# A change to a kernel

A Trainium2 kernel in raw Bass. Each change is traced through the code before it is run; then its result is given, and at the end why.

## The inputs

From the reference program:

~~~python
kernel_name = 'mk_adj_preln_d4_adj_r2_5eb3d2'
~~~

The reference program's inputs, by name, type and shape:

~~~text
x: float32 [64, 128, 64]
adj: float32 [64, 128, 128]
nodemask: bool [64, 128]
L0_gnn_W1: float32 [64, 128]
L0_gnn_b1: float32 [128]
L0_gnn_W2: float32 [128, 64]
L0_gnn_b2: float32 [64]
L1_gnn_att_W: float32 [128, 1]
L1_gnn_att_b: float32 [1]
L2_gnn_W_pre: float32 [128, 64]
L2_gnn_b_pre: float32 [64]
L2_gnn_W_post: float32 [832, 64]
L2_gnn_b_post: float32 [64]
L3_gnn_W0: float32 [64, 128]
L3_gnn_b0: float32 [128]
L3_gnn_W1: float32 [128, 128]
L3_gnn_b1: float32 [128]
L3_gnn_W2: float32 [128, 128]
L3_gnn_b2: float32 [128]
L3_gnn_Wout: float32 [128, 64]
L3_gnn_bout: float32 [64]
~~~

## The kernel

This version passes the check below. Parts that the changes do not touch are left out, as marked.

~~~python
from contextlib import ExitStack
import concourse.bass as bass
from concourse import mybir
ALU = mybir.AluOpType
ACT = mybir.ActivationFunctionType
F32 = mybir.dt.float32
BF16 = mybir.dt.bfloat16
I32 = mybir.dt.int32
U8 = mybir.dt.uint8
AX = mybir.AxisListType.X
SLOTS = 20
RING = 5
QG = 4
SG = 8
# ... lines 15 to 20 left out
LN_EPS = 1e-5
CLAMP = 1000000.0
AVG_D_LOG = 4.86
NEG_BIG = 1000000000.0
# ... lines 25 to 39 left out
    for layer in reversed(layers):
        rows = [(a, b, a in live, b in live) for a, b in layer if a in live or b in live]
        for a, b, _, _ in rows:
# ... lines 43 to 46 left out
    def __init__(self, eng, sem, per=0, turn=0):
        self.eng, self.sem, self.per, self.turn, self.k = eng, sem, per, turn, 0
# ... lines 49 to 52 left out
    def wait(self, back=0):
        if self.k > back:
            self.eng.wait_ge(self.sem, self.turn * self.per + self.k - back)
    def end(self):
        assert self.per == self.k, (self.per, self.k)
class Turns:
    def __init__(self, sem, per=1):
        self.sem, self.per = sem, per
    def begin(self, eng):
        eng.sem_inc(self.sem, 2 * self.per)
    def wait(self, eng, turn, k=None, behind=0):
        k = self.per if k is None else k
        eng.wait_ge(self.sem, (turn + (2 - behind)) * self.per + k if behind < 2 else turn * self.per + k)
def starts_free(eng, *sems):
    for s in sems:
        eng.sem_inc(s, 1)
def build(nc, x, adj, nodemask, W, out, stop=99):
    B, N, C = x.shape
    assert N == 128 and C == 64 and B % SG == 0
    HID = W["L0_gnn_W1"].shape[1]
    QUADS, SORTS = B // QG, B // SG
    with ExitStack() as ctx:
        def sb(name, shape, dt=F32):
            return ctx.enter_context(nc.sbuf_tensor(name, shape, dt))
        layer_sems = []
        def sem(name):
            layer_sems.append(nc.alloc_semaphore(name=name))
            return layer_sems[-1]
# ... lines 81 to 84 left out
        X = sb("X", [N, B, C])
        H = sb("H", [N, B, C])
        AT = sb("AT", [N, B, N], BF16)
        POS = sb("POS", [N, B, N], BF16)
        PARTS = sb("PARTS", [N, 3, B, C], BF16)
        identf = sb("identf", [N, N])
# ... lines 91 to 96 left out
        mask = sb("mask", [N, B])
# ... lines 98 to 105 left out
        def take(shape, dt=F32):
            size = 1
            for s in shape[1:]:
                size *= s
            words = size if dt == F32 or dt == I32 else size // 2
            a = used[0]
            used[0] += words
            assert used[0] <= ROOM, used[0]
            piece = room[0:shape[0], a:a + words]
            if dt != F32:
                piece = piece.bitcast(dt)
            names = "abcd"[:len(shape) - 1]
            if len(names) > 1:
                piece = piece.rearrange("p (" + " ".join(names) + ") -> p " + " ".join(names),
                                        **{n: s for n, s in zip(names, shape[1:])})
            return piece
        def stage_constants():
            used[0] = 0
            loaded, made, turned = sem("loaded"), sem("made"), sem("turned")
            mrow8, mrow = take([N, N // 4]), take([N, N])
            mrow8 = mrow8.bitcast(U8)
            with nc.psum_tensor("mT", [N, B], F32) as mT, nc.Block() as block:
# ... lines 128 to 274 left out
        centred, squared, var_ready, root_ready, mean_ready, h_ready, norm_step = [
            ctx.enter_context(nc.semaphore(n)) for n in ("centred", "squared", "var", "root", "mean", "h", "norm_step")]
        def stage_norm(n, parts):
            used[0] = 0
            CH = B // 4
# ... lines 280 to 741 left out
            def turns(name, per=1):
                return Turns(sem("pr_" + name), per)
# ... lines 744 to 804 left out
                    def two_quads(q, ahead):
                        add_logs(q, 0)
                        add_logs(q + 1, 1)
                        if ahead:
                            build(q + 2, 0)
                        artanh_over_z(q, 0)
                        artanh_over_z(q + 1, 1)
                        if ahead:
                            build(q + 3, 1)
                        weigh(q, 0)
                        weigh(q + 1, 1)
# ... lines 816 to 820 left out
                    def form(q, u):
                        built.wait(pe, q)
                        for k, t in enumerate(left[u]):
                            if k < 2:
                                copied.wait(pe, q, 4, behind=1)
                            else:
                                copied.wait(pe, q, k - 1)
                            for g in range(QG):
                                mm = nc.tensor.transpose(tp[k % 2][0:R, g, :], t[:, g, 0:R], identf[:])
                            mm.then_inc(turned.sem, 1)
                        copied.wait(pe, q)
                        clamped.wait(pe, q, behind=1)
                        lg.wait(pe, q, 1, behind=2)
                        for k, (o, K) in enumerate(((den, C + 2), (d2, C + 2), (gg[u], C + 3))):
                            for g in range(QG):
                                mm = nc.tensor.matmul(o[:, g, :], turnT[u][k + 1][0:K, g, :], turnT[u][0][0:K, g, :],
                                                      start=True, stop=True)
                            mm.then_inc(formed.sem, 1)
# ... lines 839 to 859 left out
                    def two_quads(q, ahead):
                        for u in range(2):
                            if ahead:
                                form(q + 2 + u, u)
                            turn_weights(q + u, u)
                            sum_neighbours(q + u, u)
# ... lines 866 to 907 left out
                    def two_quads(q, ahead):
                        for part in (logs, roots, artanh_logs):
                            part(q, 0)
                            part(q + 1, 1)
                        for u in range(2):
                            sigmoid(q + u, u)
                            if ahead:
                                copy_columns(q + 2 + u, u)
                            store(q + u, u)
# ... lines 917 to 945 left out
                    def two_quads(q, ahead):
                        for part in (bound, logits):
                            part(q, 0)
                            part(q + 1, 1)
                        for u in range(2):
                            if ahead:
                                clamp(q + 2 + u, u)
                            mask_weights(q + u, u)
# ... lines 954 to 956 left out
        def stage_expmap():
            step_v, pooled, acted = sem("ex_step"), sem("ex_pool"), sem("ex_act")
            cols = [take([N, B]) for _ in range(20)]
            dot, wa, c1, un2, xu, nn, la, th, kk, y2, xy, a1, dn, ca, cb, rn, nr, ff, i1, i2 = cols
            a, u, t, p = [take([N, B, C]) for _ in range(4)]
            S = SUMS[:, :, 0:C]
            bc = [N, B, C]
# ... lines 964 to 1037 left out
        def stage_degrees():
            summed, copied, col, logged = sem("dg_summed"), sem("dg_copied"), sem("dg_col"), sem("dg_logged")
            one, t = take([N, 1]), take([N, B])
            with nc.psum_tensor("dg", [N, B], F32) as dg, nc.Block() as block:
# ... lines 1042 to 1068 left out
        def load_pna():
            loaded = sem("pna_loaded")
            with nc.Block() as block:
                @block.sync
                def _(sp):
# ... lines 1074 to 1082 left out
                    sp.dma_start(bias[:, 2 * C:3 * C], W["L2_gnn_b_post"].partition_broadcast(N)).then_inc(loaded, 16)
                    sp.wait_ge(loaded, 160)
# ... lines 1085 to 1087 left out
        def stage_neighbour_terms():
            staged, turned, turn_copied, formed, q_ready, hi, r1, mid, r2, lo = [sem("nt_" + n) for n in (
                "staged", "turned", "turn_copied", "formed", "q_ready", "hi", "r1", "mid", "r2", "lo")]
            h4, hT, Q, ra, rb = take([N, QG, C]), take([N, 2, N]), take([N, QG, C]), take([N, QG, C]), take([N, QG, C])
            pt = [take([N, QG, C], BF16) for _ in range(2)]
            with ExitStack() as ps:
                tp = ps.enter_context(nc.psum_tensor("nt_tp", [N, 2, N], F32))
# ... lines 1095 to 1097 left out
                def _(pool):
                    with pool.Fori(0, QUADS) as q:
                        quad = bass.ds(q * QG, QG)
                        pool.wait_ge(turned, q + 1)
                        nc.gpsimd.tensor_copy(h4, H[:, quad, :]).then_inc(staged, 1)
                        pool.wait_ge(hi, q + 1)
                        nc.gpsimd.tensor_tensor(ra, Q, pt[0], ALU.subtract).then_inc(r1, 1)
                        pool.wait_ge(mid, q + 1)
                        nc.gpsimd.tensor_tensor(rb, ra, pt[1], ALU.subtract).then_inc(r2, 1)
                @block.tensor
                def _(pe):
                    starts_free(pe, turned)
                    with pe.Fori(0, QUADS) as q:
                        pe.wait_ge(staged, q + 1)
                        pe.wait_ge(turn_copied, q + 1)
# ... lines 1113 to 1115 left out
                        mm.then_inc(turned, 1)
                        pe.wait_ge(turn_copied, q + 2)
                        pe.wait_ge(q_ready, q + 1)
                        for g in range(QG):
                            side = slice((g % 2) * C, (g % 2) * C + C)
                            mm = nc.tensor.matmul(qp[:, g % 2, (g // 2) * C:(g // 2 + 1) * C], hT[side, g // 2, :],
                                                  wcat[side, C:2 * C], start=True, stop=True)
                            mm.then_inc(formed, 1)
                @block.scalar
                def _(act):
                    starts_free(act, turn_copied, q_ready)
                    with act.Fori(0, QUADS) as q:
                        quad = bass.ds(q * QG, QG)
                        act.wait_ge(turned, q + 2)
                        nc.scalar.copy(hT, tp[:]).then_inc(turn_copied, 1)
                        act.wait_ge(formed, q * 4 + 4)
                        act.wait_ge(lo, q + 1)
                        nc.scalar.copy(Q.rearrange("p (a b) c -> p b a c", b=2),
                                       qp[:, :, 0:2 * C].rearrange("p b (a c) -> p b a c", a=2)).then_inc(q_ready, 1)
                        act.wait_ge(q_ready, q + 2)
                        nc.scalar.copy(pt[0], Q).then_inc(hi, 1)
                        act.wait_ge(r1, q + 1)
                        nc.scalar.copy(pt[1], ra).then_inc(mid, 1)
                        act.wait_ge(r2, q + 1)
                        nc.scalar.copy(PARTS[:, 2, quad, :], rb)
                @block.vector
                def _(dve):
                    starts_free(dve, lo)
                    with dve.Fori(0, QUADS) as q:
                        quad = bass.ds(q * QG, QG)
                        dve.wait_ge(hi, q + 1)
                        nc.vector.tensor_copy(PARTS[:, 0, quad, :], pt[0])
                        dve.wait_ge(mid, q + 1)
                        nc.vector.tensor_copy(PARTS[:, 1, quad, :], pt[1]).then_inc(lo, 1)
        def stage_extremes():
# ... lines 1151 to 1158 left out
            with ExitStack() as ps:
                gat = [ps.enter_context(nc.psum_tensor(f"x_gat{b}", [N, SG, C], F32)) for b in range(RING)]
                block = ps.enter_context(nc.Block())
# ... lines 1162 to 1168 left out
                def _(pe):
                    def flip(s, r):
                        k = r % RING
                        pe.wait_ge(maxed, s * SLOTS + r + 1)
                        nc.tensor.matmul(gat[k][:], twice, pad[:, r, bass.ds(s * SG, SG)].unsqueeze(2).broadcast_to([N, SG, C]),
# ... lines 1174 to 1183 left out
                def _(dve):
                    starts_free(dve, minned)
                    with dve.Fori(0, SORTS) as s:
                        top, low = MAXQ[:, bass.ds(s * SG, SG), :], MINQ[:, bass.ds(s * SG, SG), :]
                        ahead = RING - 1
                        for r in range(ahead):
                            hot_slot(dve, s, r, hot, hot_ready, slot_ready)
                        for r in range(SLOTS + 3):
                            if r + ahead < SLOTS:
                                hot_slot(dve, s, r + ahead, hot, hot_ready, slot_ready)
# ... lines 1194 to 1197 left out
                                    nc.vector.tensor_copy(top, gat[k][:]).then_inc(maxed, 1)
                                else:
                                    dve.wait_ge(maxed, s * SLOTS + r)
                                    nc.vector.tensor_tensor(top, top, gat[k][:], ALU.max).then_inc(maxed, 1)
                            if r >= 3:
                                m = r - 3
                                k = m % RING
                                dve.wait_ge(flipped[k], s * TURN + m // RING + 1)
                                if m == 0:
                                    nc.vector.tensor_copy(low, gat[k][:]).then_inc(minned, 1)
                                else:
# ... lines 1209 to 1219 stand in the diff
                tp = ps.enter_context(nc.psum_tensor("pn_tp", [N, 2, 256], F32))
                pq = ps.enter_context(nc.psum_tensor("pn_pq", [N, 2, 512], F32))
                ag = ps.enter_context(nc.psum_tensor("pn_ag", [N, QG, N], F32))
                mt = ps.enter_context(nc.psum_tensor("pn_mt", [N, QG, 2, N], F32))
                jo = ps.enter_context(nc.psum_tensor("pn_jo", [N, 2, 512], F32))
                block = ps.enter_context(nc.Block())
                jv = jo[:, :, 0:6 * C].rearrange("p b (a s c) -> p b a s c", a=2, s=3)
# ... lines 1227 to 1367 stand in the diff
                        sp.dma_start(w0[side:side + C, :], W["L3_gnn_W0"]).then_inc(loaded, 16)
                    for k in range(2):
                        sp.dma_start(wh[:, k, :], W[f"L3_gnn_W{k + 1}"]).then_inc(loaded, 16)
                    sp.dma_start(wo, W["L3_gnn_Wout"]).then_inc(loaded, 16)
                    for k in range(3):
                        sp.dma_start(bb[:, k, :], W[f"L3_gnn_b{k}"].partition_broadcast(N)).then_inc(loaded, 16)
# ... lines 1374 to 1450 stand in the diff
            degree, rdeg, share, amp, att = [take([N, B]) for _ in range(5)]
            wcat, wm, bias = take([N, 3 * C]), take([N, 2, 3, C]), take([N, 3 * C])
            MAXQ, MINQ = take([N, B, C]), take([N, B, C])
            base = used[0]
            for stage in (load_pna, stage_degrees, stage_neighbour_terms, stage_extremes,
                          lambda: stage_general("xg_", False), stage_pna):
                used[0] = base
                stage()
        degree = rdeg = share = amp = att = wcat = wm = bias = MAXQ = MINQ = None
        def stage_attention():
            nonlocal x2, uw, ox, coef, cu, ncu, cox, hcox, selfl, SUMS
            used[0] = 0
            x2, uw, ox, coef, cu, ncu, cox, hcox, selfl = [take([N, B]) for _ in range(9)]
            SUMS = take([N, B, C + 2])
            base = used[0]
            for stage in (stage_columns, stage_pairs, stage_expmap):
                used[0] = base
                stage()
        x2 = uw = ox = coef = cu = ncu = cox = hcox = selfl = SUMS = None
        def stage_store():
            stored = sem("stored")
            with nc.Block() as block:
                @block.sync
                def _(sp):
                    sp.dma_start(out.rearrange("g i c -> i g c"), X[:]).then_inc(stored, 16)
# ... lines 1476 to 1513 left out
~~~

## The check

Each version is built for the chip and then run in the instruction-level simulator with its race detector on. The run must end, and the outputs must be finite and agree with the reference within bounds. A version can fail by a data race, a semaphore race, a deadlock, NaN or inf, wrong values, a read of memory that it has not written, or a refusal by the build. The simulator fills memory that was never written with NaN and refuses most reads of bytes that still belong to an earlier tile.

## Change 1, to the kernel above

~~~diff
--- before.py
+++ after.py
@@ -1209,11 +1209,19 @@
                                     dve.wait_ge(minned, s * SLOTS + m + 1)
                                     nc.vector.tensor_tensor(low, low, gat[k][:], ALU.min).then_inc(minned, 1)
         def stage_pna():
-            sg = {n: sem("pn_" + n) for n in ("staged", "turned", "turn_copied", "formed", "biased", "squared", "atf",
-                                             "agged", "msq", "pools", "root", "dv", "m_turned", "m_copied", "joined", "added")}
-            h4, hT, PQO = take([N, QG, C]), take([N, 2, N]), take([N, QG, 3 * C])
-            QQ, ATf, M4, MT = take([N, QG, C]), take([N, QG, N]), take([N, QG, 4 * C]), take([N, QG, 2, N])
-            m2, q2, pm, sq, vv, mx, mn, o1, o2, o3, o4 = [take([N, QG, C]) for _ in range(11)]
+            def turns(name, per=1):
+                return Turns(sem("pn_" + name), per)
+            staged, turned, copied, formed, biased = turns("staged"), turns("turned"), turns("copied"), turns("formed", QG), turns("biased")
+            squared, widened, summed, scaled, msq = turns("squared"), turns("widened"), turns("summed"), turns("scaled", 2), turns("msq")
+            parts, varied, floored, filled, rooted = turns("parts", 3), turns("varied"), turns("floored"), turns("filled", 4), turns("rooted")
+            m_turned, m_copied, joined, added = turns("m_turned"), turns("m_copied", 2), turns("joined"), turns("added", 5)
+            ready = sem("pn_ready")
+            h4, QQ, m2, q2, pm, sq, vv, mx, mn, o1, o2, o3, o4 = [[take([N, QG, C]) for _ in range(2)] for _ in range(13)]
+            hT = [take([N, 2, N]) for _ in range(2)]
+            PQO = [take([N, QG, 3 * C]) for _ in range(2)]
+            ATf = [take([N, QG, N]) for _ in range(2)]
+            M4 = [take([N, QG, 4 * C]) for _ in range(2)]
+            MT = [take([N, QG, 2, N]) for _ in range(2)]
             eps = take([N, 1])
             bc = [N, QG, C]
             with ExitStack() as ps:
@@ -1227,141 +1235,227 @@
                 @block.gpsimd
                 def _(pool):
                     P = nc.gpsimd
-                    starts_free(pool, sg["pools"])
-                    with pool.Fori(0, QUADS) as q:
+                    def stage(q, u):
+                        turned.wait(pool, q, behind=2)
+                        P.tensor_copy(h4[u], H[:, bass.ds(q * QG, QG), :]).then_inc(staged.sem, 1)
+                    def own_terms(q, u):
                         quad = bass.ds(q * QG, QG)
-                        pool.wait_ge(sg["turned"], q + 1)
-                        P.tensor_copy(h4, H[:, quad, :]).then_inc(sg["staged"], 1)
-                        pool.wait_ge(sg["biased"], q + 1)
-                        pool.wait_ge(sg["dv"], q * 8 + 1)
-                        P.tensor_tensor(pm, PQO[:, :, 0:C], share[:, quad].unsqueeze(2).broadcast_to(bc), ALU.mult).then_inc(sg["pools"], 1)
-                        P.tensor_tensor(mx, PQO[:, :, 0:C], MAXQ[:, quad, :], ALU.add).then_inc(sg["pools"], 1)
-                        P.tensor_tensor(mn, PQO[:, :, 0:C], MINQ[:, quad, :], ALU.add).then_inc(sg["pools"], 1)
-                        pool.wait_ge(sg["msq"], q + 1)
-                        P.tensor_tensor(vv, q2, sq, ALU.subtract).then_inc(sg["pools"], 1)
+                        biased.wait(pool, q)
+                        filled.wait(pool, q, behind=2)
+                        P.tensor_tensor(pm[u], PQO[u][:, :, 0:C], share[:, quad].unsqueeze(2).broadcast_to(bc), ALU.mult).then_inc(parts.sem, 1)
+                        P.tensor_tensor(mx[u], PQO[u][:, :, 0:C], MAXQ[:, quad, :], ALU.add).then_inc(parts.sem, 1)
+                        P.tensor_tensor(mn[u], PQO[u][:, :, 0:C], MINQ[:, quad, :], ALU.add).then_inc(parts.sem, 1)
+                    def variance(q, u):
+                        msq.wait(pool, q)
+                        rooted.wait(pool, q, behind=2)
+                        P.tensor_tensor(vv[u], q2[u], sq[u], ALU.subtract).then_inc(varied.sem, 1)
+                    staged.begin(pool)
+                    parts.begin(pool)
+                    varied.begin(pool)
+                    stage(0, 0)
+                    stage(1, 1)
+                    def two_quads(q, ahead):
+                        for u in range(2):
+                            if ahead:
+                                stage(q + 2 + u, u)
+                        own_terms(q, 0)
+                        own_terms(q + 1, 1)
+                        variance(q, 0)
+                        variance(q + 1, 1)
+                    with pool.Fori(0, QUADS // 2 - 1) as i:
+                        two_quads(i * 2, True)
+                    two_quads(QUADS - 2, False)
                 @block.tensor
                 def _(pe):
-                    starts_free(pe, sg["turned"], sg["agged"], sg["m_turned"], sg["joined"])
-                    with pe.Fori(0, QUADS) as q:
-                        pe.wait_ge(sg["staged"], q + 1)
-                        pe.wait_ge(sg["turn_copied"], q + 1)
+                    def turn(q, u):
+                        staged.wait(pe, q)
+                        copied.wait(pe, q, behind=1)
                         for pair in range(2):
-                            mm = nc.tensor.transpose(tp[:, pair, 0:N], h4[:, 2 * pair:2 * pair + 2, :].rearrange("p g c -> p (g c)"),
+                            mm = nc.tensor.transpose(tp[:, pair, 0:N], h4[u][:, 2 * pair:2 * pair + 2, :].rearrange("p g c -> p (g c)"),
                                                      identf[:])
-                        mm.then_inc(sg["turned"], 1)
-                        pe.wait_ge(sg["turn_copied"], q + 2)
+                        mm.then_inc(turned.sem, 1)
+                    def form(q, u):
+                        copied.wait(pe, q)
+                        biased.wait(pe, q, behind=1)
                         for g in range(QG):
                             side = slice((g % 2) * C, (g % 2) * C + C)
-                            mm = nc.tensor.matmul(pq[:, g % 2, (g // 2) * 3 * C:(g // 2 + 1) * 3 * C], hT[side, g // 2, :],
+                            mm = nc.tensor.matmul(pq[:, g % 2, (g // 2) * 3 * C:(g // 2 + 1) * 3 * C], hT[u][side, g // 2, :],
                                                   wcat[side, :], start=True, stop=True)
-                            mm.then_inc(sg["formed"], 1)
-                        pe.wait_ge(sg["squared"], q + 2)
-                        pe.wait_ge(sg["atf"], q + 2)
-                        pe.wait_ge(sg["biased"], q + 1)
+                            mm.then_inc(formed.sem, 1)
+                    def aggregate(q, u):
+                        squared.wait(pe, q)
+                        widened.wait(pe, q)
+                        scaled.wait(pe, q, behind=1)
                         for g in range(QG):
-                            nc.tensor.matmul(ag[:, g, 0:C], ATf[:, g, :], PQO[:, g, C:2 * C], start=True, stop=True)
-                            mm = nc.tensor.matmul(ag[:, g, C:2 * C], ATf[:, g, :], QQ[:, g, :], start=True, stop=True)
-                        mm.then_inc(sg["agged"], 1)
-                        pe.wait_ge(sg["dv"], q * 8 + 7)
-                        pe.wait_ge(sg["root"], q + 1)
-                        pe.wait_ge(sg["m_copied"], q * 2 + 1)
+                            nc.tensor.matmul(ag[:, g, 0:C], ATf[u][:, g, :], PQO[u][:, g, C:2 * C], start=True, stop=True)
+                            mm = nc.tensor.matmul(ag[:, g, C:2 * C], ATf[u][:, g, :], QQ[u][:, g, :], start=True, stop=True)
+                        mm.then_inc(summed.sem, 1)
+                    def turn_aggregates(q, u):
+                        filled.wait(pe, q)
+                        rooted.wait(pe, q)
+                        m_copied.wait(pe, q, behind=1)
                         for g in range(QG):
                             for k in range(2):
-                                mm = nc.tensor.transpose(mt[:, g, k, :], M4[:, g, k * N:(k + 1) * N], identf[:])
-                        mm.then_inc(sg["m_turned"], 1)
-                        pe.wait_ge(sg["m_copied"], q * 2 + 3)
+                                mm = nc.tensor.transpose(mt[:, g, k, :], M4[u][:, g, k * N:(k + 1) * N], identf[:])
+                        mm.then_inc(m_turned.sem, 1)
+                    def join(q, u):
+                        m_copied.wait(pe, q)
+                        added.wait(pe, q, 3, behind=1)
                         for g in range(QG):
                             for k in range(2):
-                                mm = nc.tensor.matmul(jo[:, g // 2, (g % 2) * 3 * C:(g % 2 + 1) * 3 * C], MT[:, g, k, :],
+                                mm = nc.tensor.matmul(jo[:, g // 2, (g % 2) * 3 * C:(g % 2 + 1) * 3 * C], MT[u][:, g, k, :],
                                                       wm[:, k].rearrange("p s c -> p (s c)"), start=(k == 0), stop=(k == 1))
-                        mm.then_inc(sg["joined"], 1)
+                        mm.then_inc(joined.sem, 1)
+                    for t in (turned, formed, summed, m_turned, joined):
+                        t.begin(pe)
+                    for u in range(2):
+                        turn(u, u)
+                        form(u, u)
+                    def two_quads(q, ahead):
+                        for u in range(2):
+                            aggregate(q + u, u)
+                            if ahead:
+                                turn(q + 2 + u, u)
+                        for u in range(2):
+                            turn_aggregates(q + u, u)
+                            if ahead:
+                                form(q + 2 + u, u)
+                        for u in range(2):
+                            join(q + u, u)
+                    with pe.Fori(0, QUADS // 2 - 1) as i:
+                        two_quads(i * 2, True)
+                    two_quads(QUADS - 2, False)
                 @block.scalar
                 def _(act):
                     S = nc.scalar
-                    starts_free(act, sg["turn_copied"], sg["m_copied"], sg["squared"], sg["atf"])
-                    act.wait_ge(sg["dv"], 1)
-                    nc.scalar.preload_act_table(ACT.Sqrt)
-                    with act.Fori(0, QUADS) as q:
-                        quad = bass.ds(q * QG, QG)
-                        act.wait_ge(sg["turned"], q + 2)
-                        S.copy(hT, tp[:, :, 0:N]).then_inc(sg["turn_copied"], 1)
-                        act.wait_ge(sg["agged"], q + 1)
-                        S.copy(ATf, AT[:, quad, :]).then_inc(sg["atf"], 1)
-                        act.wait_ge(sg["biased"], q + 1)
-                        S.activation(QQ, PQO[:, :, C:2 * C], ACT.Square).then_inc(sg["squared"], 1)
-                        act.wait_ge(sg["dv"], q * 8 + 3)
-                        act.wait_ge(sg["pools"], q * 4 + 1)
-                        S.activation(sq, m2, ACT.Square).then_inc(sg["msq"], 1)
-                        act.wait_ge(sg["dv"], q * 8 + 8)
-                        act.wait_ge(sg["m_turned"], q + 1)
-                        S.activation(M4[:, :, 3 * C:4 * C], vv, ACT.Sqrt, bias=eps).then_inc(sg["root"], 1)
-                        act.wait_ge(sg["m_turned"], q + 2)
-                        act.wait_ge(sg["joined"], q + 1)
+                    def copy_in(q, u):
+                        turned.wait(act, q)
+                        formed.wait(act, q, behind=2)
+                        S.copy(hT[u], tp[:, :, 0:N]).then_inc(copied.sem, 1)
+                    def widen(q, u):
+                        summed.wait(act, q, behind=2)
+                        S.copy(ATf[u], AT[:, bass.ds(q * QG, QG), :]).then_inc(widened.sem, 1)
+                        biased.wait(act, q)
+                        S.activation(QQ[u], PQO[u][:, :, C:2 * C], ACT.Square).then_inc(squared.sem, 1)
+                    def square_mean(q, u):
+                        scaled.wait(act, q)
+                        varied.wait(act, q, behind=2)
+                        S.activation(sq[u], m2[u], ACT.Square).then_inc(msq.sem, 1)
+                    def root(q, u):
+                        floored.wait(act, q)
+                        m_turned.wait(act, q, behind=2)
+                        S.activation(M4[u][:, :, 3 * C:4 * C], vv[u], ACT.Sqrt, bias=eps).then_inc(rooted.sem, 1)
+                    def copy_aggregates(q, u):
+                        m_turned.wait(act, q)
+                        joined.wait(act, q, behind=2)
                         for half in range(2):
-                            S.copy(MT[:, 2 * half:2 * half + 2], mt[:, 2 * half:2 * half + 2]).then_inc(sg["m_copied"], 1)
+                            S.copy(MT[u][:, 2 * half:2 * half + 2], mt[:, 2 * half:2 * half + 2]).then_inc(m_copied.sem, 1)
+                    for t in (copied, widened, squared, msq, rooted, m_copied):
+                        t.begin(act)
+                    act.wait_ge(ready, 1)
+                    S.preload_act_table(ACT.Sqrt)
+                    for u in range(2):
+                        copy_in(u, u)
+                        widen(u, u)
+                    def two_quads(q, ahead):
+                        for u in range(2):
+                            square_mean(q + u, u)
+                            if ahead:
+                                copy_in(q + 2 + u, u)
+                        for u in range(2):
+                            root(q + u, u)
+                            copy_aggregates(q + u, u)
+                            if ahead:
+                                widen(q + 2 + u, u)
+                    with act.Fori(0, QUADS // 2 - 1) as i:
+                        two_quads(i * 2, True)
+                    two_quads(QUADS - 2, False)
                 @block.vector
                 def _(dve):
                     V = nc.vector
-                    dv = sg["dv"]
-                    def wait_dv(q, k):
-                        dve.wait_ge(dv, q * 8 + k + 1)
-                    V.memset(eps, LN_EPS).then_inc(dv, 1)
-                    starts_free(dve, sg["added"])
-                    with dve.Fori(0, QUADS) as q:
+                    def add_bias(q, u):
+                        formed.wait(dve, q)
+                        filled.wait(dve, q, behind=2)
+                        summed.wait(dve, q, behind=2)
+                        V.tensor_tensor(PQO[u].rearrange("p (a b) c -> p b a c", b=2),
+                                        pq[:, :, 0:6 * C].rearrange("p b (a c) -> p b a c", a=2),
+                                        bias.unsqueeze(1).unsqueeze(1).broadcast_to([N, 2, 2, 3 * C]), ALU.add).then_inc(biased.sem, 1)
+                    def scale(q, u):
+                        rb = rdeg[:, bass.ds(q * QG, QG)].unsqueeze(2).broadcast_to(bc)
+                        summed.wait(dve, q)
+                        varied.wait(dve, q, behind=2)
+                        V.tensor_tensor(m2[u], ag[:, :, 0:C], rb, ALU.mult).then_inc(scaled.sem, 1)
+                        V.tensor_tensor(q2[u], ag[:, :, C:2 * C], rb, ALU.mult).then_inc(scaled.sem, 1)
+                    def fill(q, u):
                         quad = bass.ds(q * QG, QG)
-                        dve.wait_ge(sg["formed"], q * 4 + 4)
-                        wait_dv(q, 0)
-                        V.tensor_tensor(PQO.rearrange("p (a b) c -> p b a c", b=2),
-                                        pq[:, :, 0:6 * C].rearrange("p b (a c) -> p b a c", a=2),
-                                        bias.unsqueeze(1).unsqueeze(1).broadcast_to([N, 2, 2, 3 * C]), ALU.add).then_inc(sg["biased"], 1)
-                        dve.wait_ge(sg["agged"], q + 2)
-                        rb = rdeg[:, quad].unsqueeze(2).broadcast_to(bc)
-                        V.tensor_tensor(m2, ag[:, :, 0:C], rb, ALU.mult).then_inc(dv, 1)
-                        V.tensor_tensor(q2, ag[:, :, C:2 * C], rb, ALU.mult).then_inc(dv, 1)
-                        dve.wait_ge(sg["pools"], q * 4 + 4)
-                        wait_dv(q, 2)
-                        dve.wait_ge(sg["m_turned"], q + 1)
-                        V.tensor_tensor(M4[:, :, 0:C], m2, pm, ALU.add).then_inc(dv, 1)
-                        V.tensor_scalar(M4[:, :, C:2 * C], mx, -NEG_BIG, None, ALU.max).then_inc(dv, 1)
-                        V.tensor_scalar(M4[:, :, 2 * C:3 * C], mn, NEG_BIG, None, ALU.min).then_inc(dv, 1)
-                        V.tensor_tensor(o3, PQO[:, :, 2 * C:3 * C], X[:, quad, :], ALU.add).then_inc(dv, 1)
-                        dve.wait_ge(sg["pools"], q * 4 + 5)
-                        V.tensor_scalar(vv, vv, 0.0, None, ALU.max).then_inc(dv, 1)
-                        dve.wait_ge(sg["joined"], q + 2)
-                        o1v, o2v = [o.rearrange("p (b a) c -> p b a c", b=2) for o in (o1, o2)]
-                        ampb = amp[:, quad].rearrange("p (b a) -> p b a", b=2).unsqueeze(3).broadcast_to([N, 2, 2, C])
-                        attb = att[:, quad].rearrange("p (b a) -> p b a", b=2).unsqueeze(3).broadcast_to([N, 2, 2, C])
-                        added = sg["added"]
-                        dve.wait_ge(added, q * 4 + 1)
-                        V.tensor_tensor(o1v, jv[:, :, :, 1, :], ampb, ALU.mult).then_inc(added, 1)
-                        V.tensor_tensor(o2v, jv[:, :, :, 2, :], attb, ALU.mult).then_inc(added, 1)
-                        V.tensor_tensor(o4.rearrange("p (b a) c -> p b a c", b=2), jv[:, :, :, 0, :],
-                                        o3.rearrange("p (b a) c -> p b a c", b=2), ALU.add).then_inc(dv, 1)
-                        dve.wait_ge(added, q * 4 + 3)
-                        V.tensor_tensor(o1, o1, o2, ALU.add).then_inc(added, 1)
-                        dve.wait_ge(added, q * 4 + 4)
-                        wait_dv(q, 8)
-                        V.tensor_tensor(X[:, quad, :], o1, o4, ALU.add).then_inc(added, 1)
+                        parts.wait(dve, q)
+                        scaled.wait(dve, q)
+                        m_turned.wait(dve, q, behind=2)
+                        V.tensor_tensor(M4[u][:, :, 0:C], m2[u], pm[u], ALU.add).then_inc(filled.sem, 1)
+                        V.tensor_scalar(M4[u][:, :, C:2 * C], mx[u], -NEG_BIG, None, ALU.max).then_inc(filled.sem, 1)
+                        V.tensor_scalar(M4[u][:, :, 2 * C:3 * C], mn[u], NEG_BIG, None, ALU.min).then_inc(filled.sem, 1)
+                        added.wait(dve, q, behind=2)
+                        V.tensor_tensor(o3[u], PQO[u][:, :, 2 * C:3 * C], X[:, quad, :], ALU.add).then_inc(filled.sem, 1)
+                        varied.wait(dve, q)
+                        V.tensor_scalar(vv[u], vv[u], 0.0, None, ALU.max).then_inc(floored.sem, 1)
+                    def finish(q, u):
+                        quad = bass.ds(q * QG, QG)
+                        joined.wait(dve, q)
+                        added.wait(dve, q, behind=1)
+                        o1v, o2v, o3v, o4v = [o[u].rearrange("p (b a) c -> p b a c", b=2) for o in (o1, o2, o3, o4)]
+                        ampb, attb = [t[:, quad].rearrange("p (b a) -> p b a", b=2).unsqueeze(3).broadcast_to([N, 2, 2, C])
+                                      for t in (amp, att)]
+                        V.tensor_tensor(o1v, jv[:, :, :, 1, :], ampb, ALU.mult).then_inc(added.sem, 1)
+                        V.tensor_tensor(o2v, jv[:, :, :, 2, :], attb, ALU.mult).then_inc(added.sem, 1)
+                        V.tensor_tensor(o4v, jv[:, :, :, 0, :], o3v, ALU.add).then_inc(added.sem, 1)
+                        added.wait(dve, q, 2)
+                        V.tensor_tensor(o1[u], o1[u], o2[u], ALU.add).then_inc(added.sem, 1)
+                        added.wait(dve, q, 4)
+                        V.tensor_tensor(X[:, quad, :], o1[u], o4[u], ALU.add).then_inc(added.sem, 1)
+                    V.memset(eps, LN_EPS).then_inc(ready, 1)
+                    for t in (biased, scaled, filled, floored, added):
+                        t.begin(dve)
+                    add_bias(0, 0)
+                    add_bias(1, 1)
+                    def two_quads(q, ahead):
+                        for u in range(2):
+                            scale(q + u, u)
+                        for u in range(2):
+                            fill(q + u, u)
+                        for u in range(2):
+                            if ahead:
+                                add_bias(q + 2 + u, u)
+                        for u in range(2):
+                            finish(q + u, u)
+                    with dve.Fori(0, QUADS // 2 - 1) as i:
+                        two_quads(i * 2, True)
+                    two_quads(QUADS - 2, False)
         def stage_gcn():
             HID = W["L3_gnn_W1"].shape[0]
-            loaded = sem("gc_loaded")
-            staged, turned, turn_copied, atf = [sem("gc_" + n) for n in ("staged", "turned", "turn_copied", "atf")]
-            msg_done, msg_ready, agg_done, act_ready, out_done, added = [sem("gc_" + n) for n in (
-                "msg_done", "msg_ready", "agg_done", "act_ready", "out_done", "added")]
-            h4, hT, ATf = take([N, QG, C]), take([N, 2, N]), take([N, QG, N])
-            msg, hid = take([N, QG, HID]), take([N, QG, N])
-            y1, y2 = take([N, QG, C]), take([N, QG, C])
+            LAYERS = 3
+            loaded, even_done = sem("gc_loaded"), sem("gc_even_done")
+            def turns(name, per=1):
+                return Turns(sem("gc_" + name), per)
+            staged, turned, copied = turns("staged"), turns("turned"), turns("copied", 2)
+            messaged, biased, summed, rectified = [[turns(f"{n}{u}_", LAYERS) for u in range(2)]
+                                                   for n in ("messaged", "biased", "summed", "rectified")]
+            joined, added = turns("joined"), turns("added", 3)
+            h4 = [take([N, QG, C]) for _ in range(2)]
+            hT = [take([N, 2, N]) for _ in range(2)]
+            ATf = [take([N, QG, N]) for _ in range(2)]
+            msg = [take([N, QG, HID]) for _ in range(2)]
+            hid = [take([N, QG, N]) for _ in range(2)]
+            y1 = [take([N, QG, C]) for _ in range(2)]
+            y2 = [take([N, QG, C]) for _ in range(2)]
             w0, wh = take([N, HID]), take([N, 2, HID])
             wo, bb, bo = take([N, C]), take([N, 3, HID]), take([N, C])
-            bcm = [N, QG, HID]
             with ExitStack() as ps:
                 tp = ps.enter_context(nc.psum_tensor("gc_tp", [N, 2, 256], F32))
                 m0 = ps.enter_context(nc.psum_tensor("gc_m0", [N, 2, 512], F32))
-                mp = ps.enter_context(nc.psum_tensor("gc_mp", [N, QG, HID], F32))
-                ap = ps.enter_context(nc.psum_tensor("gc_ap", [N, QG, N], F32))
-                op = ps.enter_context(nc.psum_tensor("gc_op", [N, 2, 256], F32))
+                mp = [ps.enter_context(nc.psum_tensor(f"gc_mp{u}", [N, QG, HID], F32)) for u in range(2)]
+                ap = [ps.enter_context(nc.psum_tensor(f"gc_ap{u}", [N, QG, N], F32)) for u in range(2)]
+                op = ps.enter_context(nc.psum_tensor("gc_op", [N, 2 * QG, C], F32))
                 block = ps.enter_context(nc.Block())
-                opv = op[:].rearrange("p a (g c) -> p (a g) c", c=C)[:, 0:QG, :]
                 @block.sync
                 def _(sp):
                     for side in (0, C):
@@ -1374,77 +1468,151 @@
                     sp.dma_start(bo, W["L3_gnn_bout"].partition_broadcast(N)).then_inc(loaded, 16)
                 @block.gpsimd
                 def _(pool):
-                    with pool.Fori(0, QUADS) as q:
-                        pool.wait_ge(turned, q + 1)
-                        nc.gpsimd.tensor_copy(h4, H[:, bass.ds(q * QG, QG), :]).then_inc(staged, 1)
+                    staged.begin(pool)
+                    with pool.Fori(0, QUADS // 2) as i:
+                        for u in range(2):
+                            q = i * 2 + u
+                            turned.wait(pool, q, behind=2)
+                            nc.gpsimd.tensor_copy(h4[u], H[:, bass.ds(q * QG, QG), :]).then_inc(staged.sem, 1)
                 @block.tensor
                 def _(pe):
-                    starts_free(pe, turned, agg_done, out_done)
-                    pe.wait_ge(loaded, 144)
-                    with pe.Fori(0, QUADS) as q:
-                        pe.wait_ge(staged, q + 1)
-                        pe.wait_ge(turn_copied, q + 1)
+                    def turn(i, u):
+                        q = i * 2 + u
+                        staged.wait(pe, q)
+                        copied.wait(pe, q, behind=1)
                         for pair in range(2):
-                            mm = nc.tensor.transpose(tp[:, pair, 0:N], h4[:, 2 * pair:2 * pair + 2, :].rearrange("p g c -> p (g c)"),
+                            mm = nc.tensor.transpose(tp[:, pair, 0:N], h4[u][:, 2 * pair:2 * pair + 2, :].rearrange("p g c -> p (g c)"),
                                                      identf[:])
-                        mm.then_inc(turned, 1)
-                        pe.wait_ge(turn_copied, q + 2)
+                        mm.then_inc(turned.sem, 1)
+                    def first_message(i, u):
+                        q = i * 2 + u
+                        copied.wait(pe, q)
+                        biased[1 - u].wait(pe, i, 1, behind=1 - u)
                         for g in range(QG):
                             side = slice((g % 2) * C, (g % 2) * C + C)
-                            mm = nc.tensor.matmul(m0[:, g % 2, (g // 2) * HID:(g // 2 + 1) * HID], hT[side, g // 2, :],
+                            mm = nc.tensor.matmul(m0[:, g % 2, (g // 2) * HID:(g // 2 + 1) * HID], hT[u][side, g // 2, :],
                                                   w0[side, :], start=True, stop=True)
-                            mm.then_inc(msg_done, 1)
-                        pe.wait_ge(atf, q + 1)
-                        for layer in range(3):
-                            if layer:
-                                for g in range(QG):
-                                    mm = nc.tensor.matmul(mp[:, g, :], hid[:, g, :], wh[:, layer - 1, :], start=True, stop=True)
-                                mm.then_inc(msg_done, 1)
-                            pe.wait_ge(msg_ready, q * 3 + layer + 1)
-                            for g in range(QG):
-                                mm = nc.tensor.matmul(ap[:, g, :], msg[:, g, :], ATf[:, g, :], start=True, stop=True)
-                            mm.then_inc(agg_done, 1)
-                            pe.wait_ge(act_ready, q * 3 + layer + 1)
-                        pe.wait_ge(added, q * 3 + 1)
+                            if g == QG - 2:
+                                mm.then_inc(even_done, 1)
+                        mm.then_inc(messaged[u].sem, 1)
+                    def message(i, u, layer):
+                        q = i * 2 + u
+                        rectified[u].wait(pe, i, layer)
+                        if layer == 1:
+                            biased[u].wait(pe, i, behind=1)
+                        else:
+                            biased[u].wait(pe, i, layer)
                         for g in range(QG):
-                            mm = nc.tensor.matmul(opv[:, g, :], hid[:, g, :], wo, start=True, stop=True)
-                        mm.then_inc(out_done, 1)
+                            mm = nc.tensor.matmul(mp[u][:, g, :], hid[u][:, g, :], wh[:, layer - 1, :], start=True, stop=True)
+                        mm.then_inc(messaged[u].sem, 1)
+                    def aggregate(i, u, layer):
+                        q = i * 2 + u
+                        biased[u].wait(pe, i, layer + 1)
+                        if layer == 0:
+                            rectified[u].wait(pe, i, behind=1)
+                        else:
+                            rectified[u].wait(pe, i, layer)
+                        for g in range(QG):
+                            mm = nc.tensor.matmul(ap[u][:, g, :], msg[u][:, g, :], ATf[u][:, g, :], start=True, stop=True)
+                        mm.then_inc(summed[u].sem, 1)
+                    def join(i, u):
+                        q = i * 2 + u
+                        rectified[u].wait(pe, i)
+                        added.wait(pe, q, 1, behind=1)
+                        for g in range(QG):
+                            mm = nc.tensor.matmul(op[:, g, :], hid[u][:, g, :], wo, start=True, stop=True)
+                        mm.then_inc(joined.sem, 1)
+                    for t in [turned, joined] + messaged + summed:
+                        t.begin(pe)
+                    pe.sem_inc(even_done, 1)
+                    pe.wait_ge(loaded, 144)
+                    turn(0, 0)
+                    turn(0, 1)
+                    def two_quads(i, ahead):
+                        first_message(i, 0)
+                        first_message(i, 1)
+                        aggregate(i, 0, 0)
+                        aggregate(i, 1, 0)
+                        for layer in range(1, LAYERS):
+                            message(i, 0, layer)
+                            message(i, 1, layer)
+                            if ahead and layer == LAYERS - 1:
+                                turn(i + 1, 0)
+                            aggregate(i, 0, layer)
+                            aggregate(i, 1, layer)
+                        join(i, 0)
+                        join(i, 1)
+                        if ahead:
+                            turn(i + 1, 1)
+                    with pe.Fori(0, QUADS // 2 - 1) as i:
+                        two_quads(i, True)
+                    two_quads(QUADS // 2 - 1, False)
                 @block.scalar
                 def _(act):
-                    starts_free(act, turn_copied)
-                    with act.Fori(0, QUADS) as q:
-                        act.wait_ge(turned, q + 2)
-                        nc.scalar.copy(hT, tp[:, :, 0:N]).then_inc(turn_copied, 1)
-                        nc.scalar.copy(ATf, AT[:, bass.ds(q * QG, QG), :]).then_inc(atf, 1)
-                        for layer in range(3):
-                            act.wait_ge(agg_done, q * 3 + layer + 2)
-                            if layer == 0:
-                                act.wait_ge(out_done, q + 1)
-                            nc.scalar.activation(hid, ap[:], ACT.Relu).then_inc(act_ready, 1)
+                    def copy_in(i, u):
+                        q = i * 2 + u
+                        turned.wait(act, q)
+                        messaged[u].wait(act, i, 1, behind=1)
+                        nc.scalar.copy(hT[u], tp[:, :, 0:N]).then_inc(copied.sem, 1)
+                        summed[u].wait(act, i, behind=1)
+                        nc.scalar.copy(ATf[u], AT[:, bass.ds(q * QG, QG), :]).then_inc(copied.sem, 1)
+                    def rectify(i, u, layer):
+                        q = i * 2 + u
+                        summed[u].wait(act, i, layer + 1)
+                        if layer == 0:
+                            joined.wait(act, q, behind=2)
+                        nc.scalar.activation(hid[u], ap[u][:], ACT.Relu).then_inc(rectified[u].sem, 1)
+                    for t in [copied] + rectified:
+                        t.begin(act)
+                    copy_in(0, 0)
+                    copy_in(0, 1)
+                    def two_quads(i, ahead):
+                        for layer in range(LAYERS):
+                            rectify(i, 0, layer)
+                            if ahead and layer == LAYERS - 1:
+                                copy_in(i + 1, 0)
+                            rectify(i, 1, layer)
+                        if ahead:
+                            copy_in(i + 1, 1)
+                    with act.Fori(0, QUADS // 2 - 1) as i:
+                        two_quads(i, True)
+                    two_quads(QUADS // 2 - 1, False)
                 @block.vector
                 def _(dve):
                     V = nc.vector
-                    starts_free(dve, added)
+                    def add_bias(i, u, layer):
+                        q = i * 2 + u
+                        messaged[u].wait(dve, i, layer + 1)
+                        if layer == 0:
+                            dve.wait_ge(even_done, q + 2)
+                            summed[u].wait(dve, i, behind=1)
+                            V.tensor_tensor(msg[u].rearrange("p (a b) c -> p b a c", b=2),
+                                            m0[:, :, 0:2 * HID].rearrange("p b (a c) -> p b a c", a=2),
+                                            bb[:, 0, :].unsqueeze(1).unsqueeze(1).broadcast_to([N, 2, 2, HID]),
+                                            ALU.add).then_inc(biased[u].sem, 1)
+                        else:
+                            summed[u].wait(dve, i, layer)
+                            V.tensor_tensor(msg[u], mp[u][:], bb[:, layer, :].unsqueeze(1).broadcast_to([N, QG, HID]),
+                                            ALU.add).then_inc(biased[u].sem, 1)
+                    def finish(i, u):
+                        q = i * 2 + u
+                        quad = bass.ds(q * QG, QG)
+                        joined.wait(dve, q)
+                        added.wait(dve, q, behind=1)
+                        V.tensor_tensor(y1[u], op[:, 0:QG, :], bo.unsqueeze(1).broadcast_to([N, QG, C]), ALU.add).then_inc(added.sem, 1)
+                        added.wait(dve, q, 1)
+                        V.tensor_tensor(y2[u], y1[u], mask[:, quad].unsqueeze(2).broadcast_to([N, QG, C]), ALU.mult).then_inc(added.sem, 1)
+                        added.wait(dve, q, 2)
+                        V.tensor_tensor(X[:, quad, :], X[:, quad, :], y2[u], ALU.add).then_inc(added.sem, 1)
+                    for t in [added] + biased:
+                        t.begin(dve)
                     dve.wait_ge(loaded, 144)
-                    with dve.Fori(0, QUADS) as q:
-                        quad = bass.ds(q * QG, QG)
-                        for layer in range(3):
-                            dve.wait_ge(msg_done, q * 6 + 4 + layer)
-                            dve.wait_ge(agg_done, q * 3 + layer + 1)
-                            if layer == 0:
-                                V.tensor_tensor(msg.rearrange("p (a b) c -> p b a c", b=2),
-                                                m0[:, :, 0:2 * HID].rearrange("p b (a c) -> p b a c", a=2),
-                                                bb[:, 0, :].unsqueeze(1).unsqueeze(1).broadcast_to([N, 2, 2, HID]),
-                                                ALU.add).then_inc(msg_ready, 1)
-                            else:
-                                V.tensor_tensor(msg, mp[:], bb[:, layer, :].unsqueeze(1).broadcast_to(bcm), ALU.add).then_inc(msg_ready, 1)
-                        dve.wait_ge(out_done, q + 2)
-                        dve.wait_ge(added, q * 3 + 1)
-                        V.tensor_tensor(y1, opv, bo.unsqueeze(1).broadcast_to([N, QG, C]), ALU.add).then_inc(added, 1)
-                        dve.wait_ge(added, q * 3 + 2)
-                        V.tensor_tensor(y2, y1, mask[:, quad].unsqueeze(2).broadcast_to([N, QG, C]), ALU.mult).then_inc(added, 1)
-                        dve.wait_ge(added, q * 3 + 3)
-                        V.tensor_tensor(X[:, quad, :], X[:, quad, :], y2, ALU.add).then_inc(added, 1)
+                    with dve.Fori(0, QUADS // 2) as i:
+                        for layer in range(LAYERS):
+                            add_bias(i, 0, layer)
+                            add_bias(i, 1, layer)
+                        finish(i, 0)
+                        finish(i, 1)
         def stage_aggregation():
             nonlocal degree, rdeg, share, amp, att, wcat, wm, bias, MAXQ, MINQ
             used[0] = 0
~~~

### Trace

1. Hunks in order.
 - `stage_pna`, allocation: one set of tiles becomes pairs indexed by `u`. The `sg` semaphores become 19 `Turns` plus `ready`.
 - PNA gpsimd: `stage`, `own_terms`, `variance`. They touch h4, pm, mx, mn, vv.
 - PNA tensor: `turn`, `form`, `aggregate`, `turn_aggregates`, `join`. They touch PSUM tp, pq, ag, mt, jo.
 - PNA scalar: hT, ATf, QQ, sq, the root part of M4, MT.
 - PNA vector: PQO, m2, q2, M4, o1 to o4, X.
 - `stage_gcn`, allocation: paired tiles; `mp` and `ap` become two PSUM tensors each; `op` is reshaped; `even_done` is added.
 - GCN engines: quads interleaved in pairs, with per-`u` semaphores of `per=3`.

2. Wait arithmetic. `begin` adds 2*per. `behind=0` waits for (turn+2)*per+k, `behind=1` for (turn+1)*per+k, `behind=2` for turn*per+k. For `added` (per 5), turn 0: `behind=1` gives 10, which `begin` meets; `k=2` gives 12; turn 1 `behind=1` gives 15, which is quad 0 complete. Each counter is advanced by one engine only. Turn q+2 never needs more than quad q under `behind=2`, so the doubled buffers match.

3. PSUM sizes. PNA: tp 2*256*4 = 2 KiB, pq 4 KiB, ag 2 KiB, mt 4 KiB, jo 4 KiB, which is 8 banks. GCN with HID=128 (forced by `hid` being [N, QG, N] and fed with `ap`): tp 1, m0 2, mp 1+1, ap 1+1, op 8*64*4 = 2 KiB = 1. That is again 8, and no bank is shared between tensors.

4. SBUF space. PNA pairs hold 13*2*256 + 512 + 1536 + 1024 + 2048 + 2048 = 13824 words, about 54 KiB, roughly twice before. MAXQ, MINQ and the small tiles sit below. `ROOM` is left out, so the total cannot be held against it. `stage_expmap` alone takes 4*B*64 + 20*B words above its base, which shows the room is not small. Nothing printed says it overflows.

5. PNA, are the PSUM tiles reused safely?
 - tp: `copied.wait(pe, q, behind=1)`.
 - pq: `biased.wait(pe, q, behind=1)`.
 - ag: `scaled.wait(pe, q, behind=1)` needs both multiplies of q-1.
 - mt: `m_copied` behind 1 needs both halves.
 - jo: `added.wait(pe, q, 3, behind=1)`; the first three adds of `finish` are exactly the jo readers.
 - `formed` is counted per matmul, so the two row groups of `form` (partitions 0-63 and 64-127) are both covered by the wait for all four.
 - jo's two groups per bank run one after the other, so a later `start` clears only bits of a finished group, as the Trainium skill says of PSUM: bits are cleared, not data.

6. PNA, SBUF reuse, quad q against q-2.
 - PQO readers: gpsimd own_terms, scalar square, PE, vector o3. `add_bias` waits `filled` behind 2, and `fill` waited `parts`; it also waits `summed` behind 2, and PE waited `squared`. All four are closed.
 - m2 readers: scalar (through msq, then `varied` behind 2 in `scale`) and vector `fill`. Could `scale(q)` overwrite m2 while `fill(q-2)` still reads? `add_bias(q)` comes earlier on the same queue and waits all four `filled` of q-2.
 - q2 and sq: `varied` behind 2. vv: `rooted` behind 2, and root followed `floored`.
 - pm, mx, mn: `filled` behind 2. M4: `m_turned` behind 2 on both writers. MT: `joined` behind 2. hT: `formed` behind 2, all four. ATf and QQ: `summed` behind 2.
 - o3: `added` behind 2 before the write. Its read in `finish` follows `joined`, which follows `m_turned`, which follows all of `filled`.
 - o1, o2, o4: `added` behind 1, then waits for 2 and 4; the latter covers o4 (third) and the o1 sum (fourth).
 - eps: `ready` before the first root.

7. PNA, a cycle? Prologue: turn 0, copy 0, form 0, bias 0; then turn 1 needs stage 1 and copy 0; widen 0 needs bias 0; copy 1, form 1 and bias 1 follow.
 Middle trip with q=2: aggregate 2, scale 2, square_mean 2. turn 4 needs stage 4 (turned 2) and copied 3. copy_in 4 follows square_mean 2. aggregate 3 needs scaled 2. turn 5 needs copied 4. fill 2 needs parts 2 and varied 2; gpsimd runs stage 4, stage 5, own_terms 2 and 3, then variance 2, all fed.
 The doubtful point is scalar `widen(4)` standing ahead of `root(3)`: it needs biased 4. Vector reaches `add_bias(4)` after fill 3, which needs only square_mean 3; form 4 follows turn_aggregates 2, which needs root 2, ahead of `widen(4)`. It closes. turn_aggregates 3 then gets root 3 and m_copied 2; form 5 needs biased 4; join 2, finish 2, join 3 follow.
 The last trip drops the look-ahead calls on every engine alike: `QUADS // 2 - 1` loop trips plus one.

8. GCN, is m0 read too soon? `messaged[u]` rises on g=3, odd row group and bank 1. Row groups work concurrently, but matmuls complete in program order, so this covers the even row group too. `even_done` rises on g=2; it starts at 1 and vector waits q+2. For q=0 that is 2. So both banks are covered. m0 reuse: u=0 waits biased[1] of i-1, k=1; u=1 waits biased[0] of i, k=1. Right.

9. GCN, hT[u] overwritten while an even matmul reads? `copy_in` waits `messaged[u]` k=1, which rises on g=3 and so covers the even matmuls issued before it. It also waits `turned` of the new quad; PE issued that turn after `message(i, u, 1)`, which waited rectified, hence summed, hence biased layer 0, hence `even_done`. That path closes too, through `turned.wait(act, q)`.

10. GCN, the rest.
 - mp[u]: layer 1 waits `biased[u]` of i-1 in full, layer 2 waits k=2.
 - ap[u]: layer 0 waits `rectified[u]` of i-1, later layers k=layer.
 - msg[u]: `summed` behind 1, then k=layer.
 - hid[u]: layer 0 waits `joined` behind 2. Later layers wait summed layer+1; that aggregate waited biased layer+1, after messaged layer+1, so the message reads are finished.
 - ATf[u]: all three aggregates of the earlier pair; `copied` per 2 is waited in full by `first_message`.
 - op: `added` k=1 behind 1. y1, y2 and X are chained by k=1 and k=2.
 - Weights: nine DMAs of 16 = 144, waited by PE and vector before any read.

11. GCN, a cycle? For i=0: turn 2 stands before aggregate(0,0,2) and needs staged 2 (turned 0) and copied 1, both done. Scalar does rectify(0,0,2), copy_in(1,0), rectify(0,1,2); the copy needs summed[0]=all three and turned 2. join(0,1) needs `added` of quad 0, first step, from finish(0,0). turn(1,1) comes after the joins and needs copied 2; copy_in(1,1) follows rectify(0,1,2). No cycle is found. In the final half trip no turn is made and none is awaited.

12. Legality: gpsimd operands are all SBUF; PSUM writes by engines other than PE do not occur; matmul widths are at most 192 columns, each within a bank. The semaphore total rises by eight; release lines are left out.

13. Forecast: no fault is met. The riskiest new access is the rewrite of hT[u] in GCN `copy_in`, closed by `turned.wait(act, q)`. The residual doubt is SBUF room for the doubled PNA tiles, which the unseen `ROOM` decides. The version should pass.

Verdict before the run: it passes the check (chance of passing: 83 in 100).

### Result

The version passed the check.

## Why change 1 passed

A near version deadlocked:

~~~text
DeadlockException: Deadlock detected!
simulate(): machine quiescent with 5 timeline(s) still parked — deadlock:
  Core 0: PE waits for DVE, DVE waits for PE.
  The program has branches, so an instruction said to be still to come may never run.
  Core 0: PE is stuck at I-7901 (RegisterAlu, just before kernel.py:1512): gc_biased (Sem176) is 7 and must be >= 10. DVE I-8201 (TensorTensor, kernel.py:1580) adds 1 on each pass of its loop, and DVE is stuck in that loop at I-8209; 5 more instructions would add to it.
[cut]
~~~

From that version to this one (the hunks that bear on the fault; one other is left out):

~~~diff
--- before.py
+++ after.py
@@ -1438,6 +1438,6 @@
                 return Turns(sem("gc_" + name), per)
             staged, turned, copied = turns("staged"), turns("turned"), turns("copied", 2)
-            messaged, biased = turns("messaged", LAYERS), turns("biased", LAYERS)
-            summed, rectified = turns("summed", LAYERS), turns("rectified", LAYERS)
+            messaged, biased, summed, rectified = [[turns(f"{n}{u}_", LAYERS) for u in range(2)]
+                                                   for n in ("messaged", "biased", "summed", "rectified")]
             joined, added = turns("joined"), turns("added", 3)
             h4 = [take([N, QG, C]) for _ in range(2)]
@@ -1484,7 +1485,8 @@
                                                      identf[:])
                         mm.then_inc(turned.sem, 1)
-                    def first_message(q, u):
+                    def first_message(i, u):
+                        q = i * 2 + u
                         copied.wait(pe, q)
-                        biased.wait(pe, q, 1, behind=1)
+                        biased[1 - u].wait(pe, i, 1, behind=1 - u)
                         for g in range(QG):
                             side = slice((g % 2) * C, (g % 2) * C + C)
@@ -1493,98 +1495,106 @@
                             if g == QG - 2:
                                 mm.then_inc(even_done, 1)
-                        mm.then_inc(messaged.sem, 1)
-                    def message(q, u, layer):
-                        rectified.wait(pe, q, layer)
+                        mm.then_inc(messaged[u].sem, 1)
+                    def message(i, u, layer):
+                        q = i * 2 + u
+                        rectified[u].wait(pe, i, layer)
                         if layer == 1:
-                            biased.wait(pe, q, behind=2)
+                            biased[u].wait(pe, i, behind=1)
                         else:
-                            biased.wait(pe, q, layer)
+                            biased[u].wait(pe, i, layer)
                         for g in range(QG):
                             mm = nc.tensor.matmul(mp[u][:, g, :], hid[u][:, g, :], wh[:, layer - 1, :], start=True, stop=True)
-                        mm.then_inc(messaged.sem, 1)
-                    def aggregate(q, u, layer):
-                        biased.wait(pe, q, layer + 1)
+                        mm.then_inc(messaged[u].sem, 1)
+                    def aggregate(i, u, layer):
+                        q = i * 2 + u
+                        biased[u].wait(pe, i, layer + 1)
                         if layer == 0:
-                            rectified.wait(pe, q, behind=2)
+                            rectified[u].wait(pe, i, behind=1)
                         else:
-                            rectified.wait(pe, q, layer)
+                            rectified[u].wait(pe, i, layer)
                         for g in range(QG):
                             mm = nc.tensor.matmul(ap[u][:, g, :], msg[u][:, g, :], ATf[u][:, g, :], start=True, stop=True)
-                        mm.then_inc(summed.sem, 1)
-                    def join(q, u):
-                        rectified.wait(pe, q)
+                        mm.then_inc(summed[u].sem, 1)
+                    def join(i, u):
+                        q = i * 2 + u
+                        rectified[u].wait(pe, i)
                         added.wait(pe, q, 1, behind=1)
                         for g in range(QG):
                             mm = nc.tensor.matmul(op[:, g, :], hid[u][:, g, :], wo, start=True, stop=True)
                         mm.then_inc(joined.sem, 1)
-                    for t in (turned, messaged, summed, joined):
+                    for t in [turned, joined] + messaged + summed:
                         t.begin(pe)
                     pe.sem_inc(even_done, 1)
                     pe.wait_ge(loaded, 144)
                     turn(0, 0)
-                    turn(1, 1)
-                    def two_quads(q, ahead):
-                        first_message(q, 0)
-                        first_message(q + 1, 1)
+                    turn(0, 1)
+                    def two_quads(i, ahead):
+                        first_message(i, 0)
+                        first_message(i, 1)
+                        aggregate(i, 0, 0)
+                        aggregate(i, 1, 0)
+                        for layer in range(1, LAYERS):
+                            message(i, 0, layer)
+                            message(i, 1, layer)
+                            if ahead and layer == LAYERS - 1:
+                                turn(i + 1, 0)
+                            aggregate(i, 0, layer)
+                            aggregate(i, 1, layer)
+                        join(i, 0)
+                        join(i, 1)
                         if ahead:
-                            turn(q + 2, 0)
-                        aggregate(q, 0, 0)
-                        aggregate(q + 1, 1, 0)
-                        if ahead:
-                            turn(q + 3, 1)
-                        for layer in range(1, LAYERS):
-                            message(q, 0, layer)
-                            message(q + 1, 1, layer)
-                            aggregate(q, 0, layer)
-                            aggregate(q + 1, 1, layer)
-                        join(q, 0)
-                        join(q + 1, 1)
+                            turn(i + 1, 1)
                     with pe.Fori(0, QUADS // 2 - 1) as i:
-                        two_quads(i * 2, True)
-                    two_quads(QUADS - 2, False)
+                        two_quads(i, True)
+                    two_quads(QUADS // 2 - 1, False)
                 @block.scalar
                 def _(act):
-                    def copy_in(q, u):
+                    def copy_in(i, u):
+                        q = i * 2 + u
                         turned.wait(act, q)
-                        messaged.wait(act, q, 1, behind=2)
+                        messaged[u].wait(act, i, 1, behind=1)
                         nc.scalar.copy(hT[u], tp[:, :, 0:N]).then_inc(copied.sem, 1)
-                        summed.wait(act, q, behind=2)
+                        summed[u].wait(act, i, behind=1)
                         nc.scalar.copy(ATf[u], AT[:, bass.ds(q * QG, QG), :]).then_inc(copied.sem, 1)
-                    def rectify(q, u, layer):
-                        summed.wait(act, q, layer + 1)
+                    def rectify(i, u, layer):
+                        q = i * 2 + u
+                        summed[u].wait(act, i, layer + 1)
                         if layer == 0:
                             joined.wait(act, q, behind=2)
-                        nc.scalar.activation(hid[u], ap[u][:], ACT.Relu).then_inc(rectified.sem, 1)
-                    copied.begin(act)
-                    rectified.begin(act)
+                        nc.scalar.activation(hid[u], ap[u][:], ACT.Relu).then_inc(rectified[u].sem, 1)
+                    for t in [copied] + rectified:
+                        t.begin(act)
                     copy_in(0, 0)
-                    copy_in(1, 1)
-                    def two_quads(q, ahead):
+                    copy_in(0, 1)
+                    def two_quads(i, ahead):
                         for layer in range(LAYERS):
-                            rectify(q, 0, layer)
-                            rectify(q + 1, 1, layer)
+                            rectify(i, 0, layer)
+                            if ahead and layer == LAYERS - 1:
+                                copy_in(i + 1, 0)
+                            rectify(i, 1, layer)
                         if ahead:
-                            copy_in(q + 2, 0)
-                            copy_in(q + 3, 1)
+                            copy_in(i + 1, 1)
                     with act.Fori(0, QUADS // 2 - 1) as i:
-                        two_quads(i * 2, True)
-                    two_quads(QUADS - 2, False)
+                        two_quads(i, True)
+                    two_quads(QUADS // 2 - 1, False)
                 @block.vector
                 def _(dve):
                     V = nc.vector
-                    def add_bias(q, u, layer):
-                        messaged.wait(dve, q, layer + 1)
+                    def add_bias(i, u, layer):
+                        q = i * 2 + u
+                        messaged[u].wait(dve, i, layer + 1)
                         if layer == 0:
                             dve.wait_ge(even_done, q + 2)
-                            summed.wait(dve, q, behind=2)
+                            summed[u].wait(dve, i, behind=1)
                             V.tensor_tensor(msg[u].rearrange("p (a b) c -> p b a c", b=2),
                                             m0[:, :, 0:2 * HID].rearrange("p b (a c) -> p b a c", a=2),
                                             bb[:, 0, :].unsqueeze(1).unsqueeze(1).broadcast_to([N, 2, 2, HID]),
-                                            ALU.add).then_inc(biased.sem, 1)
+                                            ALU.add).then_inc(biased[u].sem, 1)
                         else:
-                            summed.wait(dve, q, layer)
+                            summed[u].wait(dve, i, layer)
                             V.tensor_tensor(msg[u], mp[u][:], bb[:, layer, :].unsqueeze(1).broadcast_to([N, QG, HID]),
-                                            ALU.add).then_inc(biased.sem, 1)
-                    def finish(q, u):
+                                            ALU.add).then_inc(biased[u].sem, 1)
+                    def finish(i, u):
+                        q = i * 2 + u
                         quad = bass.ds(q * QG, QG)
                         joined.wait(dve, q)
@@ -1595,13 +1605,13 @@
                         added.wait(dve, q, 2)
                         V.tensor_tensor(X[:, quad, :], X[:, quad, :], y2[u], ALU.add).then_inc(added.sem, 1)
-                    biased.begin(dve)
-                    added.begin(dve)
+                    for t in [added] + biased:
+                        t.begin(dve)
                     dve.wait_ge(loaded, 144)
                     with dve.Fori(0, QUADS // 2) as i:
                         for layer in range(LAYERS):
-                            add_bias(i * 2, 0, layer)
-                            add_bias(i * 2 + 1, 1, layer)
-                        finish(i * 2, 0)
-                        finish(i * 2 + 1, 1)
+                            add_bias(i, 0, layer)
+                            add_bias(i, 1, layer)
+                        finish(i, 0)
+                        finish(i, 1)
         def stage_aggregation():
             nonlocal degree, rdeg, share, amp, att, wcat, wm, bias, MAXQ, MINQ
~~~

The likeliest place to break was GCN's counting. `Turns.wait` asks for `(turn + 2) * per + k`, so quad q's increments must all precede quad q+1's. The engines instead alternate quads layer by layer.

The near version had one `biased` with per 3. Begin sets 6. `add_bias` of quad 0 makes it 7, which `aggregate` of quad 0 accepts. `aggregate(q + 1, 1, 0)` for quad 1 asks (1+2)*3+1 = 10, matching the message "is 7 and must be >= 10". On DVE, quad 1's `messaged.wait(dve, q, layer + 1)` also asks 10, while two first messages make only 8. So PE waits for DVE and DVE for PE. The message does not print DVE's semaphore, so that half is likely.

Here `biased[u].wait(pe, i, layer + 1)` uses one counter per u with turn i: the same aggregate asks 2*3+1 = 7, and DVE asks 7 of `messaged[1]`. Each counter now advances in its own order. The rule comes from the code.

The same diff moves `turn(q + 3, 1)` from before the layer loop to `turn(i + 1, 1)` after the joins. At the old place it would wait for a `copy_in` queued behind rectifies that PE had yet to feed (not run).

On a chip. No chip run of this version is shown, and a pass in the simulator leaves that open.

The trace in hindsight. The forecast was right. Steps 10 and 11 decided it for GCN: per-u waits and a hand run of `turn`, `copy_in`, `rectify` and the joins. The recounts hold: 19 Turns, 8 banks in each stage, 13824 words, nine DMAs for 144, eight more semaphores. The gap is that step 2 checked the arithmetic but never asked whether alternating quads keeps increments in turn order; step 11 found no cycle without naming the split counters as the reason. Steps 4 and 12 rested on left-out lines (`ROOM`, semaphore release); the pass settles space and semaphores for this build.

To carry over. When work on two quads is interleaved and a wait's target is computed as turn times per plus k, check that increments arrive in turn order; if the increments to one counter alternate between turns, giving each parity its own counter, as here, is a cure.
